# A change to a kernel

A Trainium2 kernel in Tile for eight cores. Each change is traced through the code before it is run; then its result is given, and at the end why.

## The inputs

From the reference program:

~~~python
kernel_name = 'mk_adj_ffn_d1_adj_r2_0653f6'
~~~

The reference program's inputs, by name, type and shape, before any split over the cores:

~~~text
x: bfloat16 [8, 1024, 128]
adj: bfloat16 [8, 1024, 1024]
L0_gnn_w_se: bfloat16 [3, 128]
L0_gnn_b_se: bfloat16 [3]
L0_gnn_conv1_w: bfloat16 [128, 128, 1]
L0_gnn_bn1_g: bfloat16 [128]
L0_gnn_bn1_b: bfloat16 [128]
L0_gnn_bn1_m: bfloat16 [128]
L0_gnn_bn1_v: bfloat16 [128]
L0_gnn_conv2_w: bfloat16 [128, 128, 17]
L0_gnn_bn2_g: bfloat16 [128]
L0_gnn_bn2_b: bfloat16 [128]
L0_gnn_bn2_m: bfloat16 [128]
L0_gnn_bn2_v: bfloat16 [128]
L0_gnn_w_msg: bfloat16 [128, 128]
L0_gnn_b_msg: bfloat16 [128]
L0_gnn_w_ih: bfloat16 [384, 256]
L0_gnn_b_ih: bfloat16 [384]
L0_gnn_w_hh: bfloat16 [384, 128]
L0_gnn_b_hh: bfloat16 [384]
L0_ffn_attention_mask: bfloat16 [8, 1, 1, 2048]
L0_ffn_wr: bfloat16 [128, 1]
L0_ffn_br: bfloat16 [1]
L0_ffn_w1: bfloat16 [128, 512]
L0_ffn_b1: bfloat16 [512]
L0_ffn_w2: bfloat16 [512, 128]
L0_ffn_b2: bfloat16 [128]
~~~

## The kernel

This version passes the check below.

~~~python
import concourse.bass as bass
import concourse.tile as tile
from concourse import mybir
from concourse.libnrt import PhysicalAddress, get_dma_mask_from_physical
from concourse.masks import make_identity
from concourse.replica_groups import logical_to_physical_core_id
ACT = mybir.ActivationFunctionType
ALU = mybir.AluOpType
BF = mybir.dt.bfloat16
F32 = mybir.dt.float32
CORES = ("core_a", "core_b", "hbm")
EPS = 1e-5
KSEL = 511.0
TAU = (0, 1, 4, 5, 2, 3, 6, 7)
def input_shard_spec():
    return {"x": (CORES, None, None), "adj": (CORES, None, None)}
def kernel(tc, ins, outs):
    nc = tc.nc
    pe, dve, act, pool, sp = nc.tensor, nc.vector, nc.scalar, nc.gpsimd, nc.sync
    out = outs[0][:, :, :]
    g = {k.replace("L0_", ""): v[tuple(slice(None) for _ in v.shape)] for k, v in ins.items()}
    ET = mybir.EngineType
    AX = mybir.AxisListType.X
    with (
        tc.sbuf_pool(name="const", bufs=1) as cp,
        tc.sbuf_pool(name="work", bufs=3) as wk,
        tc.psum_pool(name="pdp", bufs=4) as pdp,
        tc.psum_pool(name="pgp", bufs=4) as pgp,
    ):
        def T(shape, dt, name):
            return cp.tile(shape, dt, name=name)
        def W(shape, dt, name):
            return wk.tile(shape, dt, name=name, tag=name)
        def pd_tile(name):
            return pdp.tile([128, 512], F32, name=name, tag="pd")
        def pg_tile(name):
            return pgp.tile([128, 512], F32, name=name, tag="pg")
        def bf(p):
            return p[:].bitcast(BF)
        ident = T([128, 128], BF, "ident")
        eps1 = T([128, 1], F32, "eps1")
        dmy = T([128, 1], F32, "dmy")
        x_sb = T([128, 8, 128], BF, "x_sb")
        xv = g["x"][0].rearrange("(p t) d -> p t d", t=8)
        wse_n = T([3, 128], BF, "wse_n")
        c1_n = T([128, 128], BF, "c1_n")
        wm_n = T([128, 128], BF, "wm_n")
        c2_n = T([128, 128, 17], BF, "c2_n")
        V1 = T([4, 128], BF, "V1")
        V2 = T([4, 128], BF, "V2")
        V4 = T([6, 128], BF, "V4")
        V3 = T([128, 128], BF, "V3")
        bmsg_b = T([128, 128], BF, "bmsg_b")
        b2_r = T([128, 128], BF, "b2_r")
        br_c = T([128, 1], BF, "br_c")
        adjT = T([128, 8, 8, 128], BF, "adjT")
        av = g["adj"][0].rearrange("(p t) m -> p t m", t=8)
        wih_n = T([128, 3, 256], BF, "wih_n")
        whh_n = T([128, 3, 128], BF, "whh_n")
        w1_sb = T([128, 512], BF, "w1_sb")
        w2_sb = T([128, 4, 128], BF, "w2_sb")
        rowv = lambda nm: g[nm].rearrange("(a d) -> a d", d=128)
        with tc.manual_schedule():
            wz = T([128, 512], BF, "wz")
            dve.memset(wz[:], 0.0)
            make_identity(nc, ident[:])
            dve.memset(eps1[:], EPS)
            dve.memset(V3[:], 0.0)
            dve.memset(b2_r[:], 0.0)
            sp.dma_start(out=x_sb[:, 0:4, :], in_=xv[:, 0:4, :])
            act.dma_start(out=x_sb[:, 4:8, :], in_=xv[:, 4:8, :])
            act.activation(dmy[:], eps1[:], ACT.Sqrt)
            sp.dma_start(out=wse_n[:], in_=g["gnn_w_se"][:, :])
            sp.dma_start(out=c1_n[:], in_=g["gnn_conv1_w"].rearrange("o i k -> o (i k)"))
            sp.dma_start(out=wm_n[:], in_=g["gnn_w_msg"][:, :])
            sp.dma_start(out=bmsg_b[:], in_=rowv("gnn_b_msg").to_broadcast([128, 128]))
            sp.dma_start(out=whh_n[:], in_=g["gnn_w_hh"].rearrange("(g p) d -> p g d", p=128))
            sp.dma_start(out=c2_n[:], in_=g["gnn_conv2_w"][:, :, :])
            for i, nm in enumerate(("v", "g", "m", "b")):
                pool.dma_start(out=V1[i:i + 1, :], in_=rowv("gnn_bn1_" + nm))
            for i, nm in enumerate(("v", "g", "m", "b")):
                pool.dma_start(out=V2[i:i + 1, :], in_=rowv("gnn_bn2_" + nm))
            for i, t in enumerate(TAU):
                sp.dma_start_transpose(out=adjT[:, :, i, :], in_=av[:, t, :])
            sp.dma_start(out=V4[0:3, :], in_=rowv("gnn_b_ih"))
            sp.dma_start(out=V4[3:6, :], in_=rowv("gnn_b_hh"))
            sp.dma_start(out=wih_n[:], in_=g["gnn_w_ih"].rearrange("(g p) d -> p g d", p=128))
            sp.dma_start(out=V3[0:4, :], in_=rowv("ffn_b1"))
            sp.dma_start(out=V3[4:5, :], in_=g["ffn_wr"].rearrange("d o -> o d"))
            sp.dma_start(out=w1_sb[:], in_=g["ffn_w1"][:, :])
            sp.dma_start(out=w2_sb[:], in_=g["ffn_w2"].rearrange("(c p) d -> p c d", p=128))
            sp.dma_start(out=b2_r[0:1, :], in_=rowv("ffn_b2"))
            sp.dma_start(out=br_c[:], in_=g["ffn_br"].unsqueeze(0).to_broadcast([128, 1]))
            ones_bf = T([128, 128], BF, "ones_bf")
            dve.memset(ones_bf[:], 1.0)
            epsc = T([128, 8], F32, "epsc")
            Rt = T([128, 8, 32], BF, "Rt")
            Lt = T([128, 8, 32], BF, "Lt")
            Rr = T([128, 8, 4, 32], BF, "Rr")
            Lr = T([128, 8, 4, 32], BF, "Lr")
            dve.memset(Rr[:], 0.0)
            dve.memset(Lr[:], 0.0)
            dve.memset(Rt[:, :, 11:13], 1.0)
            dve.memset(Lt[:, :, 9:11], -0.5)
            h1q = T([128, 26, 128], BF, "h1q")
            pool.memset(epsc[:], -0.5)
            pool.memset(h1q[:, 0:8, 0:1], 0.0)
            pool.memset(h1q[:, 16:24, 127:128], 0.0)
            pool.memset(h1q[:, 24:26, 126:128], 0.0)
            def warm(n, alloc):
                p = alloc("warm")
                for _ in range(n):
                    pe.matmul(p[:], wz[:, 0:128], wz[:], start=True, stop=True)
            warm(4, pg_tile)
            pxs = (bf(pg_tile("px0")), bf(pd_tile("px1")))
            pwse = pd_tile("pwse")
            pwv = pwse[:].bitcast(BF)
            xT = T([128, 1024], BF, "xT")
            wseT = T([128, 4], BF, "wseT")
            c1v = T([128, 4], F32, "c1v")
            for h in range(2):
                for t in range(4):
                    pe.transpose(pxs[h][:, t * 128:(t + 1) * 128], x_sb[:, TAU[4 * h + t], :], ident[:])
                act.copy(xT[:, 512 * h:512 * h + 512], pxs[h][:, 0:512])
            pe.transpose(pwv[:, 0:3], wse_n[:], ident[0:3, 0:3])
            act.copy(wseT[:, 0:3], pwv[:, 0:3])
            pv1 = bf(pg_tile("pv1"))
            warm(2, pd_tile)
            ps = pd_tile("ps")
            for t in range(8):
                pe.matmul(ps[:, TAU[t] * 3:TAU[t] * 3 + 3], xT[:, t * 128:(t + 1) * 128], wseT[:, 0:3], start=True, stop=True)
            pe.matmul(ps[:, 24:27], ones_bf[:], wseT[:, 0:3], start=True, stop=True)
            pe.transpose(pv1[:, 256:260], V1[:], ident[0:4, 0:4])
            warm(1, pd_tile)
            def bn_fold(v, sc, sh, tmp):
                pool.tensor_scalar(tmp, v[:, 0:1], EPS, None, ALU.add)
                pool.tensor_tensor(tmp, tmp, epsc[:, 0:1], ALU.pow)
                pool.tensor_tensor(sc, v[:, 1:2], tmp, ALU.mult)
                pool.tensor_tensor(tmp, v[:, 2:3], sc, ALU.mult)
                pool.tensor_tensor(sh, v[:, 3:4], tmp, ALU.subtract)
            bn = T([128, 8], F32, "bn")
            st1 = T([128, 8, 6], F32, "st1")
            mean1 = T([128, 8], F32, "mean1")
            df1 = T([128, 8], F32, "df1")
            var1 = T([128, 8], F32, "var1")
            rs1 = T([128, 8], F32, "rs1")
            nmr1 = T([128, 8], F32, "nmr1")
            for t in range(8):
                dve.bn_stats(st1[:, t, :], x_sb[:, t, :])
            dve.tensor_tensor(df1[:], st1[:, :, 1], st1[:, :, 4], ALU.subtract)
            dve.tensor_tensor(var1[:], st1[:, :, 2], st1[:, :, 5], ALU.add)
            dve.scalar_tensor_tensor(df1[:], df1[:], 32.0, df1[:], ALU.mult, ALU.mult)
            dve.tensor_tensor(mean1[:], st1[:, :, 1], st1[:, :, 4], ALU.add)
            dve.tensor_tensor(var1[:], var1[:], df1[:], ALU.add)
            act.activation(rs1[:], var1[:], ACT.Sqrt, bias=eps1[:], scale=1.0 / 128)
            act.copy(c1v[:], pv1[:, 256:260])
            bn_fold(c1v, bn[:, 0:1], bn[:, 1:2], bn[:, 2:3])
            act.activation(dmy[:], eps1[:], ACT.Exp)
            dve.reciprocal(rs1[:], rs1[:])
            dve.scalar_tensor_tensor(nmr1[:], mean1[:], -0.5, rs1[:], ALU.mult, ALU.mult)
            xln = T([128, 8, 128], BF, "xln")
            for t in TAU:
                (pool if t == 7 else dve).tensor_scalar(
                    xln[:, t, :], x_sb[:, t, :], rs1[:, t:t + 1], nmr1[:, t:t + 1], ALU.mult, ALU.add)
            c2T = T([128, 17, 128], BF, "c2T")
            whT = T([128, 3, 128], BF, "whT")
            def c2_weights(k0, k1, eng, alloc):
                pk = bf(alloc("pk"))
                for k in range(k0, k1):
                    pe.transpose(pk[:, (k - k0) * 128:(k - k0 + 1) * 128], c2_n[:, :, k], ident[:])
                eng(c2T[:, k0:k1, :].rearrange("p k d -> p (k d)"), pk[:, 0:(k1 - k0) * 128])
            pw = bf(pg_tile("pw"))
            pe.transpose(pw[:, 0:128], c1_n[:], ident[:])
            pe.transpose(pw[:, 128:256], wm_n[:], ident[:])
            cmT = T([128, 256], BF, "cmT")
            act.copy(cmT[:], pw[:, 0:256])
            warm(2, pd_tile)
            xlnT = T([128, 1024], BF, "xlnT")
            xlnN = T([128, 1024], BF, "xlnN")
            pxl = [bf(pg_tile("pxl")) for h in range(2)]
            for t in range(4):
                pe.transpose(pxl[0][:, t * 128:(t + 1) * 128], xln[:, TAU[t], :], ident[:])
            act.copy(xlnT[:, 0:512], pxl[0][:, 0:512])
            c2_weights(6, 13, act.copy, pd_tile)
            def slots(s0):
                return h1q[:, s0:s0 + 8, :].rearrange("p (a b c) d -> p a b c d", a=2, b=2)
            def conv1(h, alloc=pd_tile):
                pc = alloc("pc1")
                pe.matmul(pc[:], cmT[:, 0:128], xlnT[:, h * 512:(h + 1) * 512], start=True, stop=True)
                act.activation(slots(8)[:, :, h].rearrange("p a c d -> p a (c d)"), pc[:].rearrange("p (a x) -> p a x", a=2), ACT.Relu,
                               bias=bn[:, 1:2], scale=bn[:, 0:1])
            conv1(0)
            for t in range(4, 8):
                pe.transpose(pxl[1][:, (t % 4) * 128:(t % 4 + 1) * 128], xln[:, TAU[t], :], ident[:])
            def bc(a, n):
                return a.unsqueeze(2).to_broadcast([128, 8, n])
            s_a = T([128, 8, 3], F32, "s_a")
            s_f = T([128, 8, 3], F32, "s_f")
            s_q = T([128, 8, 3], F32, "s_q")
            sq = T([128, 8], F32, "sq")
            wsum = T([128, 3], F32, "wsum")
            psv = ps[:, 0:24].rearrange("p (t c) -> p t c", c=3)
            dve.tensor_copy(out=wsum[:], in_=ps[:, 24:27])
            dve.tensor_tensor(s_f[:], psv, bc(rs1[:], 3), ALU.mult)
            dve.tensor_tensor(s_a[:], wsum[:].unsqueeze(1).to_broadcast([128, 8, 3]), bc(nmr1[:], 3), ALU.mult)
            dve.tensor_tensor(s_f[:], s_f[:], s_a[:], ALU.add)
            dve.tensor_copy(out=Lt[:, :, 0:3], in_=s_f[:])
            dve.tensor_copy(out=Rt[:, :, 0:3], in_=s_f[:])
            dve.tensor_tensor(s_q[:], s_f[:], s_f[:], ALU.mult)
            pool.tensor_copy(out=Lt[:, :, 6:9], in_=s_f[:])
            pool.tensor_copy(out=Rt[:, :, 3:6], in_=s_f[:])
            dve.tensor_tensor(Lt[:, :, 3:6], s_f[:], Lt[:, :, 0:3], ALU.subtract)
            dve.tensor_reduce(sq[:], s_q[:], AX, ALU.add)
            pool.tensor_tensor(Rt[:, :, 6:9], s_f[:], Rt[:, :, 0:3], ALU.subtract)
            dve.tensor_copy(out=Rt[:, :, 9], in_=sq[:])
            dve.tensor_tensor(Rt[:, :, 10], sq[:], Rt[:, :, 9], ALU.subtract)
            dve.tensor_scalar(Lt[:, :, 11:13], Rt[:, :, 9:11], -0.5, None, ALU.mult)
            for full, one in ((Rr, Rt), (Lr, Lt)):
                dve.tensor_copy(out=full[:, :, :, 0:13], in_=one[:, :, 0:13].unsqueeze(2).to_broadcast([128, 8, 4, 13]))
            dve.tensor_copy(out=xlnT[:, 512:1024], in_=pxl[1][:, 0:512])
            LT = T([128, 1024], BF, "LT")
            RT = T([128, 1024], BF, "RT")
            xcT = T([128, 1024], BF, "xcT")
            nmpT = T([128, 1024], BF, "nmpT")
            msg = T([128, 8, 128], BF, "msg")
            col = T([128, 10], F32, "col")
            gb = T([128, 4], F32, "gb")
            wiT = T([128, 6, 128], BF, "wiT")
            cps = {}
            opsA = ((8, None), (9, 0), (7, 1), (12, None), (13, 0), (11, 1), (15, 1), (16, None), (5, 0), (4, None), (3, 1), (1, 0), (0, None))
            opsB = ((10, None), (9, 1), (11, 0), (14, None), (13, 1), (15, 0), (7, 0), (6, None), (5, 1), (3, 0), (2, None), (1, 1))
            hs = T([128, 12, 128], BF, "hs")
            c2S = T([128, 11, 128], BF, "c2S")
            opsS = tuple((c2S[:, m, :], 2 * m, None) for m in (2, 1, 3, 0)) + ((c2T[:, 16, :], 8, None),) \
                + tuple((c2S[:, 4 + m, :], 2 * m + 1, 0) for m in range(4)) \
                + ((c2T[:, 1, :], 0, 1),) + tuple((c2S[:, 7 + m, :], 2 * m, 1) for m in (1, 2, 3)) + ((c2T[:, 15, :], 8, 1),)
            sA = T([128, 512], F32, "sA")
            sB = T([128, 512], F32, "sB")
            sAc = T([128, 2], F32, "sAc")
            tmA = T([128, 512], F32, "tmA")
            xo = T([128, 512], F32, "xo")
            def half_c(ap, c):
                return ap.rearrange("p (a c d) -> p a c d", a=2, c=2)[:, :, c, :]
            def conv2(k0, k1):
                if k0 == 0:
                    cps["S"] = pg_tile("pc2")
                o = cps["S"]
                for i in range(k0, k1):
                    w, u, c = opsS[i]
                    if c is None:
                        pe.matmul(o[:], w, hs[:, u:u + 4, :].rearrange("p u d -> p (u d)"), start=(i == 0), stop=False)
                    else:
                        pe.matmul(half_c(o[:], c), w, hs[:, u:u + 3:2, :], start=False, stop=(i == len(opsS) - 1))
            def conv2_ab(nm, k0, k1):
                ops = opsA if nm == "A" else opsB
                if k0 == 0:
                    cps[nm] = pg_tile("pc2")
                o = cps[nm]
                for i in range(k0, k1):
                    k, c = ops[i]
                    st, sp_ = i == 0, i == len(ops) - 1
                    if c is None:
                        pe.matmul(o[:], c2T[:, k, :], wide(k), start=st, stop=sp_)
                    else:
                        pe.matmul(half_c(o[:], c), c2T[:, k, :], wide(k).rearrange("p a (c d) -> p a c d", c=2)[:, :, c, :], start=st, stop=sp_)
            def wide(k):
                return h1q[:, k:k + 8, :].rearrange("p (a f) d -> p a f d", f=4)[:, :, 0:2, :].rearrange("p a c d -> p a (c d)")
            def conv2_edge(po):
                for c in range(2):
                    ks = [k for k, cc in opsA if (cc is None or cc == c) and k + c <= 7]
                    for i, k in enumerate(ks):
                        pe.matmul(po[:, c:c + 1], c2T[:, k, :], h1q[:, 8 + c + k, 127:128], start=(i == 0), stop=(i == len(ks) - 1))
            def conv2_sums(part):
                v = c2T[:, 0:16, :].rearrange("p (m f) d -> p m f d", f=4)
                if part == 0:
                    pool.tensor_tensor(c2S[:, 0:4, :], v[:, :, 0], v[:, :, 2], ALU.add)
                    return
                pool.tensor_tensor(c2S[:, 4:8, :], v[:, :, 1], v[:, :, 3], ALU.add)
                pool.tensor_tensor(c2S[:, 8:11, :], v[:, 0:3, 3], v[:, 1:4, 1], ALU.add)
            def conv2_hs():
                v = h1q[:, 2:26, :].rearrange("p (q f) d -> p q f d", f=4)
                dve.tensor_tensor(hs[:].rearrange("p (q r) d -> p q (r d)", r=2), v[:, :, 0:2].rearrange("p q r d -> p q (r d)"),
                                  v[:, :, 2:4].rearrange("p q r d -> p q (r d)"), ALU.add)
            def conv2_A():
                act.activation(sA[:], cps["A"][:], ACT.Identity, scale=bn[:, 3:4])
                pool.tensor_tensor(tmA[:], sA[:], xlnT[:, 0:512], ALU.add)
            def conv2_out(h):
                tmp = W([128, 512], BF, "ctmp")
                dve.scalar_tensor_tensor(tmp[:], cps["S" if h else "B"][:], bn[:, 3:4], xo[:] if h else tmA[:], ALU.mult, ALU.add)
                dve.tensor_scalar(xcT[:, 512 * h:512 * h + 512], tmp[:], bn[:, 4:5], 0.0, ALU.add, ALU.max)
            def conv2_xo():
                pool.tensor_tensor(xo[:], xlnT[:, 512:1024], sB[:], ALU.subtract)
                pool.tensor_tensor(xo[:, 0:256], xo[:, 0:256], sA[:, 256:512], ALU.subtract)
                xv2 = xo[:, 256:512].rearrange("p (c d) -> p c d", c=2)
                pool.tensor_tensor(xv2[:, :, 0:127], xv2[:, :, 0:127], sA[:, 0:256].rearrange("p (c d) -> p c d", c=2)[:, :, 1:128], ALU.subtract)
                pool.tensor_tensor(xv2[:, :, 127], xv2[:, :, 127], sAc[:], ALU.subtract)
            def messages(h):
                pm = pg_tile("pmsg")
                for j in range(4):
                    J = 4 * h + j
                    pe.matmul(pm[:, j * 128:(j + 1) * 128], xlnN[:, 128 * J:128 * J + 128], cmT[:, 128:256], start=True, stop=True)
                mt = W([128, 4, 128], BF, "mt")
                dve.tensor_tensor(mt[:], pm[:].rearrange("p (t d) -> p t d", t=4), bmsg_b[:].unsqueeze(1).to_broadcast([128, 4, 128]), ALU.add)
                dve.tensor_scalar(msg[:, 4 * h:4 * h + 4, :], mt[:], 0.0, None, ALU.max)
            col3 = T([128, 5], F32, "col3")
            identf = T([128, 128], F32, "identf")
            xe = T([128, 129], BF, "xe")
            he = T([128, 129], BF, "he")
            nhe = T([128, 129], BF, "nhe")
            nswr = T([128, 1], F32, "nswr")
            br_f = T([128, 1], F32, "br_f")
            sel = T([128, 2, 512], BF, "sel")
            def late_consts():
                pool.tensor_copy(out=xe[:, 0:128], in_=ident[:])
                pool.tensor_copy(out=identf[:], in_=ident[:])
                pool.tensor_scalar(he[:], xe[:], 0.5, None, ALU.mult)
                pool.tensor_scalar(nhe[:], xe[:], -0.5, None, ALU.mult)
                pool.tensor_copy(out=br_f[:], in_=br_c[:])
                for c in range(4):
                    pool.tensor_copy(out=sel[:, c // 2, (c % 2) * 256:(c % 2 + 1) * 256], in_=ident[:, c:c + 1].to_broadcast([128, 256]))
            def late_consts2():
                pw3 = pg_tile("pw3")
                pe.matmul(pw3[:, 0:1], ones_bf[:], xe[:, 128:129], start=True, stop=True)
                dve.tensor_scalar(nswr[:], pw3[:, 0:1], -1.0, None, ALU.mult)
            gw = {}
            def gate_copy(part):
                pg = gw[part]
                if part == 0:
                    dve.tensor_copy(out=wiT[:].rearrange("p k d -> p (k d)"), in_=pg[:, 0:768])
            def gate_weights(part):
                gw["raw"] = pg_tile("pgw")
                pg = gw[part] = bf(gw["raw"])
                if part == 0:
                    for a in range(3):
                        for b in range(2):
                            pe.transpose(pg[:, (2 * a + b) * 128:(2 * a + b + 1) * 128], wih_n[:, a, b * 128:(b + 1) * 128], ident[:])
                    pe.transpose(pg[:, 768:774], V4[:], ident[0:6, 0:6])
                    pe.transpose(pg[:, 776:781], V3[0:5, :], ident[0:5, 0:5])
                    conv2_edge(gw["raw"][:, 400:402])
                    dve.tensor_scalar(sAc[:], gw["raw"][:, 400:402], bn[:, 3:4], None, ALU.mult)
                    dve.tensor_copy(out=col[:, 4:10], in_=pg[:, 768:774])
                    dve.tensor_copy(out=xe[:, 128:129], in_=pg[:, 780:781])
                    dve.tensor_copy(out=col3[:], in_=pg[:, 776:781])
                    pool.tensor_tensor(gb[:, 0:2], col[:, 4:6], col[:, 7:9], ALU.add)
                    pool.tensor_scalar(gb[:, 0:2], gb[:, 0:2], 0.5, None, ALU.mult)
                    pool.tensor_scalar(gb[:, 2:3], col[:, 9:10], 0.5, None, ALU.mult)
            pts = {}
            Es = {}
            Aq = {}
            pns = {}
            A_all = T([128, 16, 512], BF, "A_all")
            def quad(h, q):
                pds = []
                for r in range(4):
                    j = 4 * q + r
                    pd = pd_tile("pd")
                    pds.append(pd)
                    pe.matmul(pd[:], LT[32 * r:32 * r + 13, j * 128:(j + 1) * 128], RT[32 * r:32 * r + 13, h * 512:(h + 1) * 512],
                              start=True, stop=True)
                Er = {}
                def finish(r, part=None):
                    j = 4 * q + r
                    if part != 1:
                        E = Er[r] = wk.tile([128, 512], BF, name="E", tag="E", bufs=4)
                        act.activation(E[:], pds[r][:], ACT.Exp, scale=2.0)
                    if part != 0:
                        dve.tensor_tensor(A_all[:, 8 * h + j, :], adjT[:, j, 4 * h:4 * h + 4, :].rearrange("m t p -> m (t p)"), Er[r][:], ALU.mult)
                return finish
            def back(n, j):
                h, o, w = n
                if j == 0:
                    pns[n] = pg_tile("pn")
                pe.matmul(pns[n][:, 0:w], msg[:, j, :], A_all[:, 8 * h + j, o:o + w], start=(j == 0), stop=(j == 7))
            PB = T([128, 1024], BF, "PB")
            gact = {nm: T([128, 1024], BF, nm) for nm in ("tr", "gq", "tz", "u", "nn", "vn")}
            GP = {}
            def pre_b(h, alloc):
                cs = slice(512 * h, 512 * h + 512)
                pb = alloc("pgb")
                pe.matmul(pb[:], whT[:, 2, :], xlnT[:, cs], start=True, stop=True)
                act.activation(PB[:, cs], pb[:], ACT.Identity, bias=gb[:, 2:3])
            G0, G1, G2 = (0, 0, 512), (1, 0, 256), (1, 256, 256)
            def cols(n):
                h, o, w = n
                return slice(512 * h + o, 512 * h + o + w)
            def pre(n, gate, alloc):
                cs = cols(n)
                p = alloc("pg" + gate)[:, 0:n[2]]
                GP[(n, gate)] = p
                if gate == "a":
                    pe.matmul(p, wiT[:, 4, :], xcT[:, cs], start=True, stop=False)
                else:
                    i = 0 if gate == "r" else 1
                    pe.matmul(p, whT[:, i, :], xlnT[:, cs], start=True, stop=False)
                    pe.matmul(p, wiT[:, 2 * i, :], xcT[:, cs], start=False, stop=False)
            def post(n, gate):
                i = {"r": 1, "z": 3, "a": 5}[gate]
                pe.matmul(GP[(n, gate)], wiT[:, i, :], nmpT[:, cols(n)], start=False, stop=(gate != "a"))
            def nm_copy(n, eng):
                eng(nmpT[:, cols(n)], pns[n][:, 0:n[2]])
            def a_tr(n):
                act.activation(gact["tr"][:, cols(n)], GP[(n, "r")], ACT.Tanh, bias=gb[:, 0:1], scale=0.5)
            def v_gq(n):
                cs = cols(n)
                dve.scalar_tensor_tensor(gact["gq"][:, cs], gact["tr"][:, cs], 1.0, PB[:, cs], ALU.add, ALU.mult)
            def a_tz(n):
                act.activation(gact["tz"][:, cols(n)], GP[(n, "z")], ACT.Tanh, bias=gb[:, 1:2], scale=0.5)
            def v_u(n):
                cs = cols(n)
                dve.tensor_tensor(gact["u"][:, cs], gact["tz"][:, cs], xlnT[:, cs], ALU.mult)
            def p_a(n):
                pe.matmul(GP[(n, "a")], ident[:], gact["gq"][:, cols(n)], start=False, stop=True)
            def a_nn(n):
                act.activation(gact["nn"][:, cols(n)], GP[(n, "a")], ACT.Tanh, bias=col[:, 6:7], scale=1.0)
            def v_vn(n):
                cs = cols(n)
                dve.tensor_tensor(gact["vn"][:, cs], gact["tz"][:, cs], gact["nn"][:, cs], ALU.mult)
            def v_mix(n):
                cs = cols(n)
                dve.tensor_tensor(gact["u"][:, cs], xlnT[:, cs], gact["nn"][:, cs], ALU.subtract)
                dve.tensor_tensor(gact["vn"][:, cs], gact["u"][:, cs], gact["tz"][:, cs], ALU.mult)
                dve.tensor_tensor(gact["u"][:, cs], gact["vn"][:, cs], gact["nn"][:, cs], ALU.add)
            xn2 = T([128, 8, 128], BF, "xn2")
            x1s = T([128, 8, 129], F32, "x1s")
            base2 = T([128, 8, 128], F32, "base2")
            xn2T = T([128, 1024], BF, "xn2T")
            w_bc = T([128, 1024], F32, "w_bc")
            wcol = T([128, 8], F32, "wcol")
            st2 = T([128, 8, 6], F32, "st2")
            mv2 = T([128, 8, 2], F32, "mv2")
            rs2 = T([128, 8], F32, "rs2")
            ve2 = T([128, 8], F32, "ve2")
            rs2p = T([128, 8], F32, "rs2p")
            nmr2 = T([128, 8], F32, "nmr2")
            wt = T([128, 8], F32, "wt")
            wf = T([128, 8], F32, "wf")
            PX = {}
            def x1_early(t0, nt, alloc):
                p = alloc("px1")
                PX[t0] = p
                for i in range(nt):
                    ts_ = slice(128 * (t0 + i), 128 * (t0 + i) + 128)
                    o = p[:, i * 129:(i + 1) * 129]
                    pe.matmul(o, xT[:, ts_], xe[:], start=(i == 0), stop=False)
                    pe.matmul(o, xlnT[:, ts_], he[:], start=False, stop=False)
            def x1_part(t0, nt, what, w, stop=False):
                p = PX[t0]
                for i in range(nt):
                    ts_ = slice(128 * (t0 + i), 128 * (t0 + i) + 128)
                    pe.matmul(p[:, i * 129:(i + 1) * 129], gact[what][:, ts_], w[:], start=False, stop=(stop and i == nt - 1))
            def x1_mm(t0, nt):
                p = PX[t0]
                for i in range(nt):
                    ts_ = slice(128 * (t0 + i), 128 * (t0 + i) + 128)
                    pe.matmul(p[:, i * 129:(i + 1) * 129], gact["u"][:, ts_], he[:], start=False, stop=(i == nt - 1))
            def x1_evac(t0, nt, eng=act.copy):
                pv = PX[t0][:, 0:nt * 129].rearrange("p (t d) -> p t d", d=129)
                eng(x1s[:, t0:t0 + nt, :], pv)
            def stats_a(src, t0, nt):
                for i in range(nt):
                    dve.bn_stats(st2[:, t0 + i, :], src[:, i, 0:128])
            def stats_g(t0, nt):
                for i in range(nt):
                    dve.bn_aggr(mv2[:, t0 + i, :], st2[:, t0 + i, :])
            def stats_e(t0, nt):
                tt = slice(t0, t0 + nt)
                dve.tensor_scalar(ve2[:, tt], mv2[:, tt, 1], EPS, None, ALU.add)
                pool.tensor_tensor(rs2[:, tt], ve2[:, tt], epsc[:, 0:nt], ALU.pow)
            def stats_b4():
                for t in range(4):
                    dve.bn_aggr(mv2[:, t, :], st2[:, t, :])
                dve.tensor_scalar(ve2[:, 0:4], mv2[:, 0:4, 1], EPS, None, ALU.add)
                pool.tensor_tensor(rs2[:, 0:4], ve2[:, 0:4], epsc[:, 0:4], ALU.pow)
            def stats_w(src, t0, nt):
                tt = slice(t0, t0 + nt)
                dve.scalar_tensor_tensor(wt[:, tt], mv2[:, tt, 0], nswr[:, 0:1], src[:, :, 128], ALU.mult, ALU.add)
            def px_view(t0, nt):
                return PX[t0][:, 0:nt * 129].rearrange("p (t d) -> p t d", d=129)
            def ln2_wcol(t0, nt):
                tt = slice(t0, t0 + nt)
                dve.tensor_tensor(wcol[:, tt], wt[:, tt], rs2[:, tt], ALU.mult)
                dve.scalar_tensor_tensor(nmr2[:, tt], mv2[:, tt, 0], -1.0, rs2[:, tt], ALU.mult, ALU.mult)
            def ln2_w(t0, nt):
                ln2_wcol(t0, nt)
                ln2_wf(t0, nt)
            def ln2_wf(t0, nt):
                tt = slice(t0, t0 + nt)
                dve.tensor_scalar(wf[:, tt], wcol[:, tt], br_f[:, 0:1], None, ALU.add)
            def x1_of(t):
                return x1s[:, t, 0:128]
            def ln2_x(eng, t0, nt):
                for t in range(t0, t0 + nt):
                    eng.tensor_scalar(xn2[:, t, :], x1_of(t), rs2[:, t:t + 1], nmr2[:, t:t + 1], ALU.mult, ALU.add)
            def base_scale(t0, n, eng):
                eng.tensor_scalar(rs2p[:, t0:t0 + n], rs2[:, t0:t0 + n], 1.0, None, ALU.add)
            def base_tile(t, eng):
                eng.tensor_scalar(base2[:, t, :], x1_of(t), rs2p[:, t:t + 1], nmr2[:, t:t + 1], ALU.mult, ALU.add)
            WR = {}
            def w_copy(t0, nt, eng):
                eng(w_bc[:, t0 * 128:(t0 + nt) * 128], WR[t0][:, 0:nt * 128])
            def w_rows(t0, nt, alloc, eng=act.copy):
                pw_ = WR[t0] = alloc("pwr")
                for i in range(nt):
                    pe.transpose(pw_[:, i * 128:(i + 1) * 128], wcol[:, t0 + i:t0 + i + 1].to_broadcast([128, 128]), identf[:])
                if eng is not None:
                    w_copy(t0, nt, eng)
            def xn2_T(t0, nt, alloc, eng=act.copy):
                p2 = bf(alloc("p2"))
                for i in range(nt):
                    pe.transpose(p2[:, i * 128:(i + 1) * 128], xn2[:, t0 + i, :], ident[:])
                XT[t0] = p2
                if eng is not None:
                    xn2T_copy(t0, nt, eng)
            XT = {}
            def xn2T_copy(t0, nt, eng):
                eng(xn2T[:, t0 * 128:(t0 + nt) * 128], XT[t0][:, 0:nt * 128])
            M = T([128, 8, 1024], BF, "M")
            nle = T([128, 4], F32, "nle")
            nleN = T([128, 4], BF, "nleN")
            half = T([128, 1], BF, "half")
            sg = T([128, 8], F32, "sg")
            def compare(t, t0, t1, eng=dve):
                eng.tensor_scalar(M[:, t, t0 * 128:t1 * 128], w_bc[:, t0 * 128:t1 * 128], wcol[:, t:t + 1], None, ALU.is_lt)
            def compare_sum(t):
                dve.tensor_scalar(M[:, t, 0:512], w_bc[:, 0:512], wcol[:, t:t + 1], 0.0, ALU.is_lt, ALU.add,
                                  accum_out=nle[:, t - 4:t - 3])
            def compare_sign(t, t0=0):
                cs = slice(128 * t0, 128 * t0 + 512)
                act.activation(M[:, t, cs], w_bc[:, cs], ACT.Sign, bias=wcol[:, t:t + 1], scale=-1.0,
                               accum_out=sg[:, t:t + 1] if t >= 4 and t0 == 0 else None)
            hT = T([128, 4, 1024], BF, "hT")
            PH = {}
            def p_ffn1(t0, nt, c, alloc):
                cs = slice(t0 * 128, (t0 + nt) * 128)
                ph = PH[c] = alloc("ph")
                pe.matmul(ph[:, 0:nt * 128], w1_sb[:, c * 128:(c + 1) * 128], xn2T[:, cs], start=True, stop=True)
            def a_gelu(t0, nt, c):
                cs = slice(t0 * 128, (t0 + nt) * 128)
                ph = PH[c]
                act.activation(hT[:, c, cs], ph[:, 0:nt * 128], ACT.Gelu_apprx_tanh, bias=col3[:, c:c + 1], scale=1.0)
            def ffn1_mm(t0, c2, alloc):
                cs = slice(t0 * 128, (t0 + 2) * 128)
                ph = PH[(t0, c2)] = alloc("ph")
                pe.matmul(ph[:], V3[:], sel[:, c2, :], start=True, stop=False)
                for i in range(2):
                    c = 2 * c2 + i
                    pe.matmul(ph[:, i * 256:(i + 1) * 256], w1_sb[:, c * 128:(c + 1) * 128], xn2T[:, cs], start=False, stop=(i == 1))
            def ffn1_act(t0, c2):
                cs = slice(t0 * 128, (t0 + 2) * 128)
                act.activation(hT[:, 2 * c2:2 * c2 + 2, cs], PH[(t0, c2)][:].rearrange("p (c n) -> p c n", c=2), ACT.Gelu_apprx_tanh)
            def ffn1_half(t0, c2, alloc):
                ffn1_mm(t0, c2, alloc)
                ffn1_act(t0, c2)
            def ffn1_pair(t0, alloc):
                ffn1_half(t0, 0, alloc)
                ffn1_half(t0, 1, alloc)
            PY = {}
            def ffn2_b2(t0, nt, alloc):
                py = alloc("py")
                pe.matmul(py[:, 0:nt * 128], ones_bf[:], b2_r[:].unsqueeze(1).to_broadcast([128, nt, 128]), start=True, stop=False)
                for i in range(nt):
                    PY[t0 + i] = py[:, i * 128:(i + 1) * 128]
            def ffn2_a(t0, nt, alloc):
                ffn2_b2(t0, nt, alloc)
                ffn2_mm(t0, nt, 0)
            def ffn2_mm(t0, nt, c2):
                for i in range(nt):
                    t = t0 + i
                    for c in (2 * c2, 2 * c2 + 1):
                        pe.matmul(PY[t], hT[:, c, t * 128:(t + 1) * 128], w2_sb[:, c, :], start=False, stop=(c == 3 and i == nt - 1))
            def ffn2_b(t0, nt):
                ffn2_mm(t0, nt, 1)
            def ffn2(t0, nt, alloc):
                ffn2_a(t0, nt, alloc)
                ffn2_b(t0, nt)
            pl = bf(pd_tile("pl"))
            pr = bf(pd_tile("pr"))
            pk3 = bf(pg_tile("pk"))
            for k in range(4):
                pe.transpose(pk3[:, k * 128:(k + 1) * 128], c2_n[:, :, 13 + k], ident[:])
            for a in range(3):
                pe.transpose(pk3[:, (4 + a) * 128:(5 + a) * 128], whh_n[:, a, :], ident[:])
            pe.transpose(pk3[:, 896:900], V2[:], ident[0:4, 0:4])
            act.copy(c2T[:, 13:17, :].rearrange("p k d -> p (k d)"), pk3[:, 0:512])
            act.copy(whT[:, 0:2, :].rearrange("p k d -> p (k d)"), pk3[:, 512:768])
            act.mul(whT[:, 2, :], pk3[:, 768:896], 0.5)
            for t in range(8):
                pe.transpose(pr[:, t * 128:(t + 1) * 128], Rr[:, TAU[t]].rearrange("p r c -> p (r c)"), ident[:])
            for t in range(8):
                pe.transpose(pl[:, t * 128:(t + 1) * 128], Lr[:, t].rearrange("p r c -> p (r c)"), ident[:])
            dve.tensor_copy(out=slots(16)[:, :, 0, :, 0:127], in_=slots(8)[:, :, 0, :, 1:128])
            dve.tensor_copy(out=RT[:], in_=pr)
            act.copy(LT[:].rearrange("k (p t) -> k t p", t=8), pl.rearrange("k (t p) -> k t p", t=8))
            conv2_ab("A", 0, 3)
            conv1(1, pg_tile)
            for b in range(2):
                dve.tensor_copy(out=xlnN[:].rearrange("d (p a b c) -> d b a c p", a=2, b=2, c=2)[:, b],
                                in_=xlnT[:, 512 * b:512 * b + 512].rearrange("d (a c p) -> d a c p", a=2, c=2))
            conv2_ab("A", 3, 6)
            f = quad(0, 0)
            for r in range(4):
                f(r, 0)
            dve.tensor_copy(out=col[:, 0:4], in_=pk3[:, 896:900])
            dve.tensor_copy(out=slots(0)[:, :, 0, :, 1:128], in_=slots(8)[:, :, 0, :, 0:127])
            messages(0)
            conv2_ab("A", 6, 8)
            dve.tensor_copy(out=slots(0)[:, :, 1, :, 1:128], in_=slots(8)[:, :, 1, :, 0:127])
            pool.tensor_copy(out=slots(16)[:, :, 1, :, 0:127], in_=slots(8)[:, :, 1, :, 1:128])
            pool.tensor_copy(out=h1q[:, 24:26, 0:126], in_=h1q[:, 8:10, 2:128])
            bn_fold(col, bn[:, 3:4], bn[:, 4:5], bn[:, 5:6])
            messages(1)
            for r in range(4):
                f(r, 1)
            pk2 = bf(pg_tile("pk"))
            for k in range(6):
                pe.transpose(pk2[:, k * 128:(k + 1) * 128], c2_n[:, :, k], ident[:])
            act.copy(c2T[:, 0:6, :].rearrange("p k d -> p (k d)"), pk2[:, 0:768])
            conv2_sums(0)
            conv2_ab("B", 0, 5)
            f = quad(0, 1)
            conv2_ab("B", 5, 8)
            f(0)
            f(1)
            conv2_ab("A", 8, 13)
            conv2_A()
            conv2_hs()
            f(2)
            f(3)
            conv2_ab("B", 8, 12)
            act.activation(sB[:], cps["B"][:], ACT.Identity, scale=bn[:, 3:4])
            gate_weights(0)
            conv2_sums(1)
            late_consts()
            f = quad(1, 0)
            for j in range(4):
                back(G0, j)
            gate_copy(0)
            conv2_out(0)
            for r in range(4):
                f(r)
            pre_b(0, pg_tile)
            for j in range(4, 8):
                back(G0, j)
            nm_copy(G0, act.copy)
            f = quad(1, 1)
            pre(G0, "r", pg_tile)
            post(G0, "r")
            f(0)
            a_tr(G0)
            conv2(0, 1)
            v_gq(G0)
            f(1)
            pre(G0, "z", pg_tile)
            post(G0, "z")
            a_tz(G0)
            pre(G0, "a", pg_tile)
            post(G0, "a")
            conv2_xo()
            last = pool.memset(half[:], 0.5)
        tc.hold_ready_signals([list(range(8))], behind=last.ins)
        with tc.manual_schedule():
            p_a(G0)
            conv2(1, 3)
            a_nn(G0)
            v_mix(G0)
            f(2)
            f(3)
            act.activation(dmy[:], eps1[:], ACT.Gelu_apprx_tanh)
            late_consts2()
            x1_early(0, 2, pd_tile)
            x1_early(2, 2, pd_tile)
            conv2(3, 14)
            conv2_out(1)
            x1_mm(0, 2)
            x1_mm(2, 2)
            P0, P2 = px_view(0, 2), px_view(2, 2)
            pre_b(1, pd_tile)
            for j in range(8):
                back(G1, j)
            nm_copy(G1, act.copy)
            stats_a(P0, 0, 2)
            stats_a(P2, 2, 2)
            stats_b4()
            stats_w(P0, 0, 2)
            stats_w(P2, 2, 2)
            pre(G1, "r", pg_tile)
            pre(G1, "z", pg_tile)
            pre(G1, "a", pd_tile)
            post(G1, "r")
            post(G1, "z")
            post(G1, "a")
            a_tr(G1)
            a_tz(G1)
            x1_evac(0, 2)
            x1_evac(2, 2)
            v_gq(G1)
            v_u(G1)
            for j in range(8):
                back(G2, j)
            nm_copy(G2, act.copy)
            ln2_w(0, 4)
            ln2_x(pool, 0, 2)
            p_a(G1)
            a_nn(G1)
            pre(G2, "r", pg_tile)
            pre(G2, "z", pd_tile)
            post(G2, "r")
            a_tr(G2)
            post(G2, "z")
            a_tz(G2)
            ln2_x(dve, 2, 2)
            v_vn(G1)
            w_rows(0, 4, pd_tile, act.copy)
            pre(G2, "a", pd_tile)
            post(G2, "a")
            x1_early(4, 2, pg_tile)
            v_gq(G2)
            v_u(G2)
            p_a(G2)
            a_nn(G2)
            xn2_T(0, 4, pd_tile, act.copy)
            base_scale(0, 4, pool)
            base_tile(0, pool)
            compare(2, 0, 4, pool)
            compare(0, 0, 4)
            compare_sign(1)
            x1_part(4, 2, "u", he)
            x1_part(4, 2, "nn", he)
            x1_part(4, 2, "vn", nhe, True)
            x1_early(6, 2, pg_tile)
            x1_part(6, 2, "u", he)
            x1_part(6, 2, "nn", he)
            P4 = px_view(4, 2)
            P6 = px_view(6, 2)
            v_vn(G2)
            x1_part(6, 2, "vn", nhe, True)
            stats_a(P4, 4, 2)
            stats_g(4, 2)
            stats_e(4, 2)
            x1_evac(4, 2)
            stats_a(P6, 6, 2)
            stats_g(6, 2)
            stats_w(P4, 4, 2)
            stats_e(6, 2)
            stats_w(P6, 6, 2)
            p_ffn1(0, 4, 0, pd_tile)
            a_gelu(0, 4, 0)
            p_ffn1(0, 4, 1, pd_tile)
            a_gelu(0, 4, 1)
            ffn1_half(0, 1, pd_tile)
            ffn1_mm(2, 1, pd_tile)
            ln2_wcol(4, 2)
            compare_sum(4)
            ln2_wcol(6, 2)
            x1_evac(6, 2, dve.tensor_copy)
            compare_sign(5)
            compare_sign(7)
            compare_sum(6)
            ln2_wf(4, 4)
            base_scale(4, 4, dve)
            compare(3, 0, 4)
            ln2_x(pool, 4, 4)
            base_tile(1, pool)
            base_tile(2, pool)
            base_tile(3, pool)
            pcnt = pg_tile("pcnt")
            nj = [0]
            def counts(*js):
                for j in js:
                    for t in range(4):
                        pe.matmul(pcnt[:, t:t + 1], M[:, j, t * 128:(t + 1) * 128], half[:] if j in (1, 5, 7) else ones_bf[:, 0:1],
                                  start=(nj[0] == 0), stop=(nj[0] == 31))
                        nj[0] += 1
            counts(0, 1, 2)
            ffn2_a(0, 2, pg_tile)
            w_rows(4, 2, pd_tile, None)
            w_rows(6, 2, pd_tile, None)
            ffn2_b(0, 2)
            w_copy(4, 2, act.copy)
            w_copy(6, 2, act.copy)
            xn2_T(4, 2, pd_tile, None)
            counts(4, 5)
            ffn2_a(2, 2, pg_tile)
            counts(6, 3, 7)
            ffn1_act(2, 1)
            xn2T_copy(4, 2, dve.tensor_copy)
            xn2_T(6, 2, pg_tile, None)
            compare_sign(7, 4)
            xn2T_copy(6, 2, act.copy)
            gsel = T([128, 8], F32, "gsel")
            ffn1_half(4, 0, pd_tile)
            ffn2_b(2, 2)
            ffn1_half(4, 1, pd_tile)
            NP = 4
            PT = 8 // NP
            o_sb = [T([128, PT, 128], BF, "o_sb%d" % i) for i in range(NP)]
            recv = [T([128, 8, PT, 128], BF, "recv%d" % i) for i in range(NP)]
            def final(t):
                dve.scalar_tensor_tensor(o_sb[t // PT][:, t % PT, :], PY[t], gsel[:, t:t + 1],
                                         base2[:, t, :], ALU.mult, ALU.add)
            base_tile(4, pool)
            base_tile(5, pool)
            dve.scalar_tensor_tensor(gsel[:, 0:4], pcnt[:, 0:4], KSEL - 192.0, wf[:, 0:4], ALU.is_lt, ALU.mult)
            final(0)
            final(1)
            dve.tensor_scalar(nleN[:, 0:4:2], nle[:, 0:4:2], -1.0, 256.0, ALU.mult, ALU.add)
            dve.tensor_scalar(nleN[:, 1:4:2], sg[:, 5:8:2], -0.5, None, ALU.mult)
            compare(4, 4, 8)
            compare(5, 4, 8)
            final(2)
            final(3)
            compare(6, 4, 8)
            base_tile(6, dve)
            ffn1_half(6, 0, pd_tile)
            pcn2 = pg_tile("pcn2")
            def counts2(*js):
                for j in js:
                    for t in range(4):
                        pe.matmul(pcn2[:, t:t + 1], M[:, j, (4 + t) * 128:(5 + t) * 128], half[:] if j == 7 else ones_bf[:, 0:1],
                                  start=False, stop=(j == 6 and t == 3))
            ffn2_b2(4, 2, pg_tile)
            pe.matmul(pcn2[:, 0:4], ident[:], nleN[:], start=True, stop=False)
            counts2(4, 5, 7)
            ffn2_mm(4, 2, 0)
            counts2(6)
            ffn2_b(4, 2)
            for c in (2, 3):
                p_ffn1(6, 2, c, pd_tile)
                a_gelu(6, 2, c)
            dve.scalar_tensor_tensor(gsel[:, 4:8], pcn2[:, 0:4], KSEL - 320.0, wf[:, 4:8], ALU.is_lt, ALU.mult)
            final(4)
            final(5)
            base_tile(7, dve)
            ffn2(6, 2, pd_tile)
            final(6)
            final(7)
        ov = out.rearrange("b (p t) d -> p b t d", t=8)
        with tc.collective(replica_groups=[list(range(8))], shared_outs=[r[:] for r in recv], sems=NP) as cc:
            for arm in tc.SwitchCoreId([ET.Pool, ET.SP, ET.Activation], n=128):
                rank = arm.logical % 8
                root = PhysicalAddress.from_phys(logical_to_physical_core_id(arm.logical - rank, arm.node_id_4))
                if rank:
                    mask = get_dma_mask_from_physical(arm.pa.phys, root.phys)
                    for i in range(NP):
                        cc.remote_dma(recv[i][:, rank], o_sb[i][:], remote_sem=cc.sems[i], pid=root.pnc, routing_id=root.rid, dma_engine_mask=mask)
                else:
                    base = arm.logical
                    total = 0
                    for r_ in range(1, 8):
                        src = logical_to_physical_core_id(base + r_, arm.node_id_4)
                        total += bin(get_dma_mask_from_physical(src, root.phys)).count("1")
                    cc.wait_entry_barrier(synchronizes=[r[:] for r in recv])
                    for i in range(NP):
                        sp.dma_start(out=ov[:, 0, TAU[PT * i]:TAU[PT * i] + PT], in_=o_sb[i][:])
                        cc.wait_inc(cc.sems[i], total, acquire=[recv[i][:]])
                        sp.dma_start(out=ov[:, 1:8, TAU[PT * i]:TAU[PT * i] + PT], in_=recv[i][:, 1:8])
~~~

## The check

Each version is built for the chip and then run in the instruction-level simulator with its race detector on. The run must end, and the outputs must be finite and agree with the reference within bounds. A version can fail by a data race, a semaphore race, a deadlock, NaN or inf, wrong values, a read of memory that it has not written, or a refusal by the build. The simulator fills memory that was never written with NaN and refuses most reads of bytes that still belong to an earlier tile. Tile gives a tile its slot at its first write; tiles of one tag take their slots in the order in which the code first writes them, while other ready work may be reordered; a deadlock over slots is found when the kernel is built.

## Change 1, to the kernel above

~~~diff
--- before.py
+++ after.py
@@ -752,14 +752,13 @@
             ln2_wcol(4, 2)
             compare_sum(4)
             ln2_wcol(6, 2)
-            x1_evac(6, 2, dve.tensor_copy)
             compare_sign(5)
             compare_sign(7)
             compare_sum(6)
-            ln2_wf(4, 4)
-            base_scale(4, 4, dve)
             compare(3, 0, 4)
-            ln2_x(pool, 4, 4)
+            ln2_x(pool, 4, 2)
+            x1_evac(6, 2, pool.tensor_copy)
+            ln2_x(pool, 6, 2)
             base_tile(1, pool)
             base_tile(2, pool)
             base_tile(3, pool)
@@ -784,6 +783,10 @@
             counts(6, 3, 7)
             ffn1_act(2, 1)
             xn2T_copy(4, 2, dve.tensor_copy)
+            base_scale(4, 4, dve)
+            ln2_wf(4, 4)
+            dve.tensor_scalar(nleN[:, 0:4:2], nle[:, 0:4:2], -1.0, 256.0, ALU.mult, ALU.add)
+            dve.tensor_scalar(nleN[:, 1:4:2], sg[:, 5:8:2], -0.5, None, ALU.mult)
             xn2_T(6, 2, pg_tile, None)
             compare_sign(7, 4)
             xn2T_copy(6, 2, act.copy)
@@ -803,8 +806,6 @@
             dve.scalar_tensor_tensor(gsel[:, 0:4], pcnt[:, 0:4], KSEL - 192.0, wf[:, 0:4], ALU.is_lt, ALU.mult)
             final(0)
             final(1)
-            dve.tensor_scalar(nleN[:, 0:4:2], nle[:, 0:4:2], -1.0, 256.0, ALU.mult, ALU.add)
-            dve.tensor_scalar(nleN[:, 1:4:2], sg[:, 5:8:2], -0.5, None, ALU.mult)
             compare(4, 4, 8)
             compare(5, 4, 8)
             final(2)
~~~

### Trace

1. The diff, hunk by hunk.
 - Hunk 1 removes `x1_evac(6, 2, dve.tensor_copy)`, `ln2_wf(4, 4)` and `base_scale(4, 4, dve)`. It splits `ln2_x(pool, 4, 4)` into `ln2_x(pool, 4, 2)` and `ln2_x(pool, 6, 2)`, with `x1_evac(6, 2, pool.tensor_copy)` between. Touched: PSUM tile `PX[6]` (tag "pg"), `x1s[:, 6:8, :]`, `xn2[:, 4:8, :]`.
 - Hunk 2 adds, after `xn2T_copy(4, 2, dve.tensor_copy)`: `base_scale(4, 4, dve)`, `ln2_wf(4, 4)` and the two writes of `nleN`. Touched: `rs2p`, `wf`, `nleN`, `nle`, `sg`.
 - Hunk 3 removes the two `nleN` writes from after `final(1)`.

2. The evacuation's operands. `x1_evac` does `pv = PX[t0][:, 0:nt * 129].rearrange("p (t d) -> p t d", d=129)` and `eng(x1s[:, t0:t0 + nt, :], pv)`. With t0=6, nt=2, the input is 258 fp32 columns, 1032 bytes, inside one 2 KiB bank; the output is `x1s[:, 6:8, :]`, shape [128, 2, 129]. Shapes agree, and the argument order (out, in) is the one used with `dve.tensor_copy`.

3. Which memory holds the input? `x1_early(6, 2, pg_tile)` runs `p = alloc("px1")` and `PX[t0] = p`; `pg_tile` takes from `pgp`, made by `tc.psum_pool(name="pgp", bufs=4)`. So `PX[6]` lies in PSUM. Its writers are `pe.matmul` calls, whose only output memory is PSUM. No line rebinds `PX[6]` to an SBUF copy.

4. Which engine reads it? `pe, dve, act, pool, sp = nc.tensor, nc.vector, nc.scalar, nc.gpsimd, nc.sync`, so `pool.tensor_copy` is a GpSimd instruction. It is not an engine-agnostic op that could be routed elsewhere; the engine is named. The Trainium skill's page "PSUM — Partial Sum Buffer" states that GpSimd has no PSUM read or write port and that any GpSimd instruction with a PSUM operand fails the back end's verifier.

5. Could another pool instruction in the kernel show such a read to be possible? `bn_fold` reads `c1v` and `col`, both SBUF copies. `conv2_A` first moves `cps["A"]` to `sA` on `act`, then `pool` reads `sA`. `conv2_xo` reads `sA`, `sB`, `sAc`, `xlnT`. `late_consts` reads `ident` and `br_c`; `base_tile` on pool reads `x1s`. Every pool operand is in SBUF, so nothing contradicts step 4: the new line is an illegal operand.

6. Order within pool. `ln2_x(pool, 4, 2)` reads `x1s[:, 4:6]`, written by `x1_evac(4, 2)` on act, and `rs2`, `nmr2` columns 4 to 5 from `stats_e(4, 2)` and `ln2_wcol(4, 2)`. `ln2_x(pool, 6, 2)` reads `x1s[:, 6:8]` after the evacuation in code order, and columns 6 to 7 after `ln2_wcol(6, 2)`. Apart from the operand's memory, the data flow is whole.

7. Is `wf` or `rs2p` read before the moved writes? `wf[:, 4:8]` is first read by the `gsel[:, 4:8]` line, far later. `rs2p[:, 4:8]` is first read by `base_tile(4, pool)`, after hunk 2's position. `ln2_wf(4, 4)` reads `wcol[:, 4:8]`, already written. Both moves close.

8. Is `nleN` complete before its matmul? `nle[:, 0:4:2]` takes columns 0 and 2, written by `compare_sum(4)` and `compare_sum(6)`. `sg[:, 5:8:2]` takes columns 5 and 7, written by `compare_sign(5)` and `compare_sign(7)` with t0=0. All four precede the new place. The later `compare_sign(7, 4)` passes `accum_out=None`, so column 7 keeps its value. The reader, `pe.matmul(pcn2[:, 0:4], ident[:], nleN[:], ...)`, comes later. Values are unchanged.

9. Slot order in "pg": `PX[6]` is released after its last reader. That reader moves to pool, behind `ln2_x(pool, 4, 2)`, which depends on nothing allocated after `PX[6]`. No circular wait appears.

10. Weighing. The moved DVE lines keep their producers and consumers in order, and the split of `ln2_x` is sound. The one certain fault, on every schedule and met before simulation, is `x1_evac(6, 2, pool.tensor_copy)`: GpSimd reading a PSUM tile. The forecast is a refusal by the build.

Verdict before the run: the build refuses it (chance of passing: 3 in 100).

### Result

The version was refused by the build.

~~~text
ValueError: I-835 (InstTensorCopy): ins[0], tensor 'px1_782', is in PSUM, which the Pool engine (nc.gpsimd) cannot read or write, and the compiler refuses it. Issue this instruction on nc.vector or nc.scalar, or give it a tensor in SBUF
~~~

## Trying a fix

Steps 3 and 4 found this fault: `px1_782`, the message's `ins[0]`, is `PX[6]` from `pg_tile`, read by `x1_evac(6, 2, pool.tensor_copy)`. The repair needs an engine that reads PSUM; `act.copy`, the helper's default, keeps the copy off `dve`, as the change intends.

~~~diff
--- before.py
+++ after.py
@@ -758,5 +758,5 @@
             compare(3, 0, 4)
             ln2_x(pool, 4, 2)
-            x1_evac(6, 2, pool.tensor_copy)
+            x1_evac(6, 2, act.copy)
             ln2_x(pool, 6, 2)
             base_tile(1, pool)
~~~

`x1_evac(4, 2)` already makes the same copy on `act`. The new copy follows `compare_sign(7)`, waits for nothing that depends on `ln2_x(pool, 6, 2)`, and then frees `PX[6]`, so no slot cycle forms. That pool read gains a wait on `act`, which Tile supplies. No tile or table function is added. The main risk is a second fault hidden by the refusal, but the moved `nleN`, `wf` and `rs2p` writes keep their producers and readers in order. Chance of passing: 94 in 100.

The patched version passed the check.

The run confirms that, with the evacuation on `act`, the build accepts the version and the check passes; the patched version was not run on a chip. The patch cures the fault. It gives up only the pool copy: `dve` stays free of it, while the ScalarE queue gains one instruction and `ln2_x(pool, 6, 2)` waits for another engine. The moved `nleN`, `wf` and `rs2p` lines passed with it; no run tested them alone.

## Why change 1 failed

The rule that decides the case is that GpSimd can neither read nor write PSUM, while ScalarE and VectorE can. The message states the first half, and the PSUM page of the Trainium skill states both. The refusal depends on no schedule or value. Before the change, `x1_evac(6, 2, dve.tensor_copy)` protected these lines: pool met the data only in `x1s`, an SBUF tile.

On a chip. The build refuses this version, so no program exists and nothing reaches a chip.

The trace in hindsight. The forecast was right, and steps 3 and 4 decided it. Step 2's count holds: 2 × 129 = 258 fp32 columns, 1032 bytes, under 2048. Step 5 leaves out some pool reads, such as `compare(2, 0, 4, pool)`, which reads `w_bc` and `wcol`, and `conv2_sums`, which reads `c2T`; these also read only SBUF tiles, so its conclusion stands. The accumulator columns in step 8 match the code. The patched version keeps the moved `ln2_wf`, `base_scale` and `nleN` lines and the split of `ln2_x`, so the order that steps 6 to 8 followed passed the check, with the evacuation on `act`. Step 9's slot order was not run with the reader on pool.

To carry over. When a change hands any instruction to `nc.gpsimd`, follow each operand, read or written, back to the pool that allocated it; a tile from a PSUM pool must be evacuated by VectorE or ScalarE.
